# Per-part snapshots of the running expert counts for the tile layout of a routed mixture-of-experts block

A Trainium2 kernel in raw Bass, reviewed for correctness before it was run.

## The reference

~~~python
import numpy as np
import jax
import jax.numpy as jnp
def _softmax(x, axis=-1):
    return jax.nn.softmax(x, axis=axis)
def _gelu(x):
    return jax.nn.gelu(x, approximate=True)
def _silu(x):
    return jax.nn.silu(x)
def _sigmoid(x):
    return jax.nn.sigmoid(x)
def _layernorm(x, axis=-1, eps=1e-05):
    m = jnp.mean(x, axis=axis, keepdims=True)
    v = jnp.var(x, axis=axis, keepdims=True)
    return (x - m) / jnp.sqrt(v + eps)
def _scatter_add(tgt, idx, src, axis=0):
    return tgt.at[idx].add(src)
def _segment_sum(src, seg, n):
    return jax.ops.segment_sum(src, seg, n)
kernel_name = 'mk_seq_preln_d1_jaxref_r4_531247'
def setup_inputs(seed: int=0):
    np.random.seed(seed)
    _w = jnp.asarray
    def _L0_attn_setup():
        import jax, jax.numpy as jnp
        import numpy as np
        D_MODEL = 256
        NHEAD = 16
        HEAD_DIM = D_MODEL // NHEAD
        key = jax.random.key(seed)
        ks = jax.random.split(key, 5)
        s = 1.0 / np.sqrt(D_MODEL)
        x = jax.random.normal(ks[0], (4, 512, D_MODEL), dtype=jnp.float32)
        W_qkv = jax.random.uniform(ks[1], (D_MODEL, 3 * D_MODEL), jnp.float32, -s, s)
        b_qkv = jax.random.uniform(ks[2], (3 * D_MODEL,), jnp.float32, -s, s)
        W_out = jax.random.uniform(ks[3], (D_MODEL, D_MODEL), jnp.float32, -s, s)
        b_out = jax.random.uniform(ks[4], (D_MODEL,), jnp.float32, -s, s)
        return {'x': x, 'W_qkv': W_qkv, 'b_qkv': b_qkv, 'W_out': W_out, 'b_out': b_out}
    _L0_attn_in = _L0_attn_setup()
    def _L0_ffn_setup():
        import jax, jax.numpy as jnp
        import numpy as np
        B, L, D, H, E, TOP_K = (4, 512, 256, 1024, 8, 2)
        LN_EPS = 1e-05
        key = jax.random.key(seed)
        ks = jax.random.split(key, 8)
        x = jax.random.normal(ks[0], (B, L, D), dtype=jnp.float32)
        gate_w = jax.random.normal(ks[1], (D, E), dtype=jnp.float32) / np.sqrt(D)
        w1 = jax.random.normal(ks[2], (E, D, H), dtype=jnp.float32) / np.sqrt(D)
        b1 = jnp.zeros((E, H), dtype=jnp.float32)
        w2 = jax.random.normal(ks[3], (E, H, D), dtype=jnp.float32) / np.sqrt(H)
        b2 = jnp.zeros((E, D), dtype=jnp.float32)
        gamma = jnp.ones((D,), dtype=jnp.float32)
        beta = jnp.zeros((D,), dtype=jnp.float32)
        return {'x': x, 'gate_w': gate_w, 'w1': w1, 'b1': b1, 'w2': w2, 'b2': b2, 'gamma': gamma, 'beta': beta}
    _L0_ffn_in = _L0_ffn_setup()
    _d = {'L0_attn_x': _L0_attn_in['x'], 'L0_attn_W_qkv': _L0_attn_in['W_qkv'], 'L0_attn_b_qkv': _L0_attn_in['b_qkv'], 'L0_attn_W_out': _L0_attn_in['W_out'], 'L0_attn_b_out': _L0_attn_in['b_out'], 'L0_ffn_gate_w': _L0_ffn_in['gate_w'], 'L0_ffn_w1': _L0_ffn_in['w1'], 'L0_ffn_b1': _L0_ffn_in['b1'], 'L0_ffn_w2': _L0_ffn_in['w2'], 'L0_ffn_b2': _L0_ffn_in['b2'], 'L0_ffn_gamma': _L0_ffn_in['gamma'], 'L0_ffn_beta': _L0_ffn_in['beta']}
    _x0 = _d['L0_attn_x']
    _d['L0_attn_x'] = jax.random.normal(jax.random.fold_in(jax.random.key(seed), 1), (8, 512, 256), dtype=_x0.dtype)
    del _x0
    return _d
def reference(L0_attn_x, L0_attn_W_qkv, L0_attn_b_qkv, L0_attn_W_out, L0_attn_b_out, L0_ffn_gate_w, L0_ffn_w1, L0_ffn_b1, L0_ffn_w2, L0_ffn_b2, L0_ffn_gamma, L0_ffn_beta):
    def _L0_attn_ref(x, W_qkv, b_qkv, W_out, b_out):
        import jax, jax.numpy as jnp
        import numpy as np
        D_MODEL = 256
        NHEAD = 16
        HEAD_DIM = D_MODEL // NHEAD
        B, S, _ = x.shape
        scale = HEAD_DIM ** (-0.5)
        qkv = x @ W_qkv + b_qkv
        qkv = qkv.reshape(B, S, 3, NHEAD, HEAD_DIM)
        q = qkv[:, :, 0].transpose(0, 2, 1, 3)
        k = qkv[:, :, 1].transpose(0, 2, 1, 3)
        v = qkv[:, :, 2].transpose(0, 2, 1, 3)
        scores = jnp.einsum('bhqd,bhkd->bhqk', q, k) * scale
        causal = jnp.triu(jnp.ones((S, S), dtype=bool), k=1)
        scores = jnp.where(causal[None, None], -jnp.inf, scores)
        attn = jax.nn.softmax(scores, axis=-1)
        out = jnp.einsum('bhqk,bhkd->bhqd', attn, v)
        out = out.transpose(0, 2, 1, 3).reshape(B, S, D_MODEL)
        return out @ W_out + b_out
    def _L0_ffn_ref(x, gate_w, w1, b1, w2, b2, gamma, beta):
        import jax, jax.numpy as jnp
        import numpy as np
        B, L, D, H, E, TOP_K = (4, 512, 256, 1024, 8, 2)
        LN_EPS = 1e-05
        residual = x
        mu = jnp.mean(x, axis=-1, keepdims=True)
        var = jnp.mean(jnp.square(x - mu), axis=-1, keepdims=True)
        xn = (x - mu) * jax.lax.rsqrt(var + LN_EPS) * gamma + beta
        probs = jax.nn.softmax(jnp.einsum('bld,de->ble', xn, gate_w), axis=-1)
        w, idx = jax.lax.top_k(probs, TOP_K)
        w = w / jnp.sum(w, axis=-1, keepdims=True)
        cw = jnp.sum(w[..., None] * jax.nn.one_hot(idx, E, dtype=x.dtype), axis=2)
        h = jax.nn.gelu(jnp.einsum('bld,edh->eblh', xn, w1) + b1[:, None, None, :], approximate=False)
        out_e = jnp.einsum('eblh,ehd->ebld', h, w2) + b2[:, None, None, :]
        output = jnp.einsum('ble,ebld->bld', cw, out_e)
        return output + residual
    x = L0_attn_x
    x = x + _L0_attn_ref(_layernorm(x, axis=-1), L0_attn_W_qkv, L0_attn_b_qkv, L0_attn_W_out, L0_attn_b_out)
    x = x + _L0_ffn_ref(_layernorm(x, axis=-1), L0_ffn_gate_w, L0_ffn_w1, L0_ffn_b1, L0_ffn_w2, L0_ffn_b2, L0_ffn_gamma, L0_ffn_beta)
    return x
_drawn_inputs = setup_inputs
def setup_inputs(seed=0):
    import zlib
    import numpy as np
    out = dict(_drawn_inputs(seed))
    spreads = {'L0_ffn_b1': (0.0, 0.314),
     'L0_ffn_b2': (0.0, 0.1),
     'L0_ffn_gamma': (1.0, 0.2),
     'L0_ffn_beta': (0.0, 0.1)}
    factors = {}
    for name, (base, spread) in spreads.items():
        noise = np.random.default_rng([zlib.crc32(name.encode()), seed]).standard_normal(out[name].shape)
        drawn = base * np.exp(spread * noise) if base else spread * noise
        out[name] = jnp.asarray(drawn.astype(out[name].dtype))
    for name, factor in factors.items():
        out[name] = (out[name] * factor).astype(out[name].dtype)
    return out
~~~

## The kernel before

This version failed with a data race:

~~~text
RaceCondition: Single-core race (core 0)
READ(arena) without proper synchronization with prior op WRITE(arena) which is DVE instruction #797, but this READ is only synchronized with DVE instructions through #796.
Prior Instruction I-23696 : DVE TensorScalarPtr wait:S[vector_steps]>=380 out=[dt.float32@arena_set+1816:[[20440, 128], [1, 8]]] in=[dt.float32@arena_set+1816:[[20440, 128], [1, 8]], 1, dt.float32@arena_set+20276:[[20440, 128], [1, 8]]] op0=AluOpType.mult reverse0=False op1=AluOpType.add reverse1=False apply_transpose=False is_tensor_scalar_addr=False is_scalar_tensor_tensor=True is_tensor_tensor_scan=False negate_second_output=False  update:S[counted]++1
Current Instruction I-23697 : DVE TensorScalarPtr out=[dt.float32@arena_set+18676:[[20440, 128], [1, 8]]] in=[dt.float32@arena_set+2038:[[20440, 128], [1, 8]], -256, dt.float32@arena_set+1816:[[20440, 128], [1, 8]]] op0=AluOpType.mult reverse0=False op1=AluOpType.add reverse1=False apply_transpose=False is_tensor_scalar_addr=False is_scalar_tensor_tensor=True is_tensor_tensor_scan=False negate_second_output=False  update:S[vector_steps]++1
~~~

Parts that the change does not touch are left out, as marked.

~~~python
import math
from contextlib import ExitStack
import concourse.bass as bass
import concourse.mybir as mybir
ALU = mybir.AluOpType
ACT = mybir.ActivationFunctionType
AX = mybir.AxisListType
F32 = mybir.dt.float32
F16 = mybir.dt.float16
BF16 = mybir.dt.bfloat16
I32 = mybir.dt.int32
P = 128
NEG = -1.0e30
EPS = 1e-5
class Area:
    def __init__(self, base, start, end):
        self.base, self.at, self.end = base, start, end
    def take(self, words, dt=F32, **dims):
        a, self.at = self.at, self.at + words
        assert self.at <= self.end, (self.at, self.end)
        v = self.base[:, a:a + words]
        if dt != F32:
# ... lines 23 to 41 left out
def build(nc, t):
    B, T, D = t["L0_attn_x"].shape
    E, _, F = t["L0_ffn_w1"].shape
    HD = 16
    H = D // HD
    SCALE = HD ** -0.5
    KC = D // P
    FC = F // P
    TT = T // P
    NT = B * TT
    N = B * T
    HG = 4
    NG = H // HG
    UNITS = B * NG
    TOPK = 2
    TILE = 256
    TC = TILE // P
    TILES = N * TOPK // TILE + E - 1
    SC = TILES * TC
    LOCAL = N // P
    assert N <= 4096
    ROW = D + E
    PAIR, HALF_ROWS = 2, P // 2
    HQ = HG // PAIR
    STACK, TOPS = 3 * HD, 2
    BITS, SHIFT = 11, 13
    EW = 2 * KC * F
    HALF = EW // 4
    LATE = 2
    MIDDLE = range(2, E - LATE)
    EARLY = B
    PARTS = []
    for batches in (B // 2, B * 3 // 4, B):
        full = -((E * (TILE - 1) - batches * T * TOPK) // TILE) if batches < B else TILES
        first_tile = sum(n for _, n, _ in PARTS)
        PARTS.append((batches, full - first_tile, first_tile))
    PART_OF = [i for i, (_, n, _) in enumerate(PARTS) for _ in range(n)]
    LAST_PART = len(PARTS) - 1
    ctx = ExitStack()
    with ctx:
        sems = {}
        def sem(name):
            if name not in sems:
                sems[name] = ctx.enter_context(nc.semaphore(name))
            return sems[name]
        def dram(name, shape, dt):
            return nc.dram_tensor(name, shape, dt).ap()
        qk_dram = dram("qk_parts", (2, B, H, 3, HD, T), F16)
        v_dram = dram("v_rows", (B, T, H, 2 * HD), F32)
        o_dram = dram("weighed_values", (2, P, T), F32)
        inverse_dram = dram("inverse_sums", (2, HG, T), F32)
        rows_dram = dram("token_rows", (N + P, ROW), F32)
        acc_dram = t["out"]
        slots_dram = dram("slot_tokens", (E * N, 1), I32)
        late_dram = dram("late_weights", (6, P, 2, HALF), F16)
        weights = ctx.enter_context(nc.sbuf_tensor("weights", [P, E * EW], F32))
        WORDS = 20440
        arena = ctx.enter_context(nc.sbuf_tensor("arena", [P, WORDS], F32))
        banks = ctx.enter_context(nc.psum_tensor("banks", [P, 8, 512], F32))
        keep = Area(arena, 0, 3040)
        ident = keep.take(P)
        ident_h = keep.take(P // 2, F16)
        mask_b = keep.take(P // 2, BF16)
        upper_b = keep.take(P // 2, BF16)
        ones_b = keep.take(P // 2, BF16)
        prefer = keep.take(E)
        gamma = keep.take(D)
        beta = keep.take(D)
        b_out = keep.take(D)
        w_out = keep.take(KC * D, k=KC, n=D)
        gate_w = keep.take(KC * E, k=KC, e=E)
        iota_16 = keep.take(P // 2, F16)
        token_of = keep.take(NT, I32)
        spare_row = keep.take(LOCAL, I32)
        running = keep.take(E)
        b1_sb = keep.take(E * FC, e=E, c=FC)
        stat = keep.take(32)
        tops = keep.take(2 * E, m=2, e=E)
        qk_stat = keep.take(24)
        tile_f = keep.take(TILES)
        tile_of = keep.take(TILES, I32)
        taken = keep.take(E)
        slot_token = [keep.take(n * TC + LOCAL, I32) for _, n, _ in PARTS]
        b1_now = [keep.take(FC) for _ in range(2)]
        share = keep.take(TC * E, c=TC, e=E)
        weight = [keep.take(TC) for _ in range(2)]
        weight_u = [keep.take(TC) for _ in range(2)]
        HEAD = keep.at
        S_TOP, S_SCALE, S_TMP, S_UNDO = stat[:, 0:8], stat[:, 8:12], stat[:, 16:24], stat[:, 24:28]
        UNDO_1, UNDO_2 = stat[:, 28:29], stat[:, 29:30]
        SCALE_W = [S_SCALE[:, 0:1], S_SCALE[:, 1:2]]
        SCALE_X, SCALE_H = S_SCALE[:, 2:3], S_SCALE[:, 3:4]
        Q_OWN, Q_ALL, Q_TMP, Q_SCALE, Q_UNDO = (qk_stat[:, a:a + n] for a, n in ((0, 4), (4, 4), (8, 4), (12, 2), (14, 2)))
        EXP_SCALE = qk_stat[:, 16:17]
        a2 = Area(arena, HEAD, WORDS)
        lent = Area(weights, (E - LATE) * EW, E * EW)
        stacks = [[a2.take(HQ * T // 2, F16, h=HQ, t=T) for _ in range(2)] for _ in range(4)]
        q_st, k_st = [pair[0] for pair in stacks], [pair[1] for pair in stacks]
        STACKS_END = a2.at
        PT_AT, PT_LEN = (0, 640, 1024, 512), TT * (TT + 1) // 2 * P
        p_T = [area.take(HG * PT_LEN, h=HG, c=PT_LEN) for area in (lent, a2)]
        v_one = [area.take(TT * HG * 2 * HD, t=TT, h=HG, d=2 * HD) for area in (lent, a2)]
        LENT = -(-(HG * PT_LEN + TT * HG * 2 * HD) // HALF)
        assert LENT == late_dram.shape[0] and LENT * HALF == 3 * EW // 2
        o_raw = a2.take(T)
        o_dense = [a2.take(T) for _ in range(KC)]
        o_inverse = [a2.take(T) for _ in range(KC)]
        sums = [a2.take(HG * TT) for _ in range(2)]
        turned = a2.take(KC * T, k=KC, t=T)
        x2 = a2.take(TT * D, t=TT, d=D)
        rows = a2.take(TT * D, t=TT, d=D)
        W_AT = a2.at
        w_parts = a2.take(EW // 4, F16, s=2, w=F)
        w_high, w_low = w_parts[:, 0, :], w_parts[:, 1, :]
        w_raw = a2.take(HALF)
        W_END = a2.at
        top = [a2.take(HG * TT, j=PAIR, h=HQ, t=TT) for _ in range(2)]
        top_small = a2.take(HG * TT, j=PAIR, h=HQ, t=TT)
        top_part = a2.take(TOPS * HG * TT // 2, F16, s=TOPS, j=PAIR, h=HQ, t=TT)
        top_T = a2.take(P // 2, F16)
        moments = a2.take(TT * 6, t=TT, s=6)
        mean_var = a2.take(TT * 2, t=TT, s=2)
        newton = [a2.take(2 * TT, n=2, t=TT) for _ in range(3)]
        shift = a2.take(2 * TT, n=2, t=TT)
        one_more = a2.take(TT)
        logit = a2.take(TT * E, t=TT, e=E)
        g1, g2 = a2.take(TT * E, t=TT, e=E), a2.take(TT * E, t=TT, e=E)
        first, second, gap, one, share_1 = (a2.take(TT) for _ in range(5))
        choice = a2.take(TT * TOPK * E, t=TT, k=TOPK, e=E)
        orders = a2.take(TT * TOPK, t=TT, k=TOPK)
        chosen = a2.take(TT * E // 2, BF16, t=TT, e=E)
        before = a2.take(TT * E, t=TT, e=E)
        by_choice = a2.take(TT * TOPK * E, t=TT, k=TOPK, e=E)
        rank, chunk, row_base, slot_at = (a2.take(TT * TOPK, dt, t=TT, k=TOPK) for dt in (F32, I32, F32, F32))
        slot_index = [a2.take(TT * TOPK, I32, t=TT, k=TOPK) for _ in range(2)]
        counts = a2.take((TT + 1) * E)
        shares = a2.take(TT * E, t=TT, e=E)
        a1 = Area(weights, MIDDLE.start * EW, MIDDLE.stop * EW)
        x_in = [a1.take(TT * D, t=TT, d=D) for _ in range(4)]
        x_norm = [a1.take(TT * D, t=TT, d=D) for _ in range(2)]
        x_T = [a1.take(KC * T, k=KC, t=T) for _ in range(2)]
        w_qkv = a1.take(KC * 3 * D, k=KC, n=3 * D)
        b_qk = a1.take(2 * KC)
        b_v = a1.take(D)
        qk_full = [a1.take(T) for _ in range(2)]
        qk_part = [a1.take(2 * T // 2, F16, s=2, t=T) for _ in range(2 * KC)]
        v_out = a1.take(2 * TT * D, t=TT, h=H, d=2 * HD)
        moments_1 = [a1.take(2 * TT * 6, t=2 * TT, s=6) for _ in range(2)]
# ... lines 190 to 192 left out
        y = [a3.take(TC * D, c=TC, d=D) for _ in range(2)]
        left, tiles_int, first_chunk, source_chunk = (a3.take(E, dt) for dt in (F32, I32, I32, I32))
        tiles_e, ends, starts, ones_e, newly = (a3.take(E) for _ in range(5))
        ended = a3.take(max(n for _, n, _ in PARTS) * E, j=max(n for _, n, _ in PARTS), e=E)
        table = a3.take(2 * E * LOCAL, I32, e=E, c=2 * LOCAL)
        a4 = Area(arena, HEAD, STACKS_END)
        gathered = [a4.take(TC * ROW, c=TC, d=ROW) for _ in range(3)]
        assert a4.at <= HEAD + 2 * 2 * (HQ * T // 2)
        xt_high = [a4.take(KC * TILE // 2, F16, k=KC, s=TILE) for _ in range(2)]
        xt_low = [a4.take(KC * TILE // 2, F16, k=KC, s=TILE) for _ in range(2)]
        h_32 = [a4.take(2 * TILE, c=2, s=TILE) for _ in range(2)]
        a5 = Area(arena, STACKS_END, STACKS_END + HG * PT_LEN)
        h_high = a5.take(FC * TILE // 2, F16, c=FC, s=TILE)
        h_low = a5.take(FC * TILE // 2, F16, c=FC, s=TILE)
        b2_all = a5.take(E * D)
        weighed_b2 = [a5.take(TC * D, c=TC, d=D) for _ in range(2)]
# ... lines 209 to 214 left out
        W_SPLITS = len(splits)
        def place_of_piece(e_, m_, k_):
            return w_sb[:, e_, m_ * EW // 2 + k_ * HALF:m_ * EW // 2 + (k_ + 1) * HALF]
        UNIT = 48
        M_SLOTS = 5
        COMBOS = 5
        E_USES = [(j, ((h, 0, 0),)) if part == 0 else (j, ((h, 3, 0), (h, 1, P)))
                  for h in range(HQ) for part in range(2) for j in range(PAIR)]
        E_USES += [(j, ((0, 2, 0), (1, 2, 2 * P))) for j in range(PAIR)]
        W_ORDER = (0, 3, 1, 2)
        AHEAD = 2 * M_SLOTS + 2
# ... lines 226 to 228 left out
        for u in range(UNITS):
# ... lines 230 to 244 left out
            after = base + UNIT
            for i, kt in enumerate(W_ORDER):
                at(after + (6, 16, 24, 34)[i], "weigh", (u, kt))
            at(after + 41, "copy_o", u)
# ... lines 249 to 269 left out
        for b in range(B):
# ... lines 271 to 306 left out
            for tt in range(TT):
                at(base + 506 + 12 * tt, "place", (b, tt))
        for i, (batches, n, first_tile) in enumerate(PARTS):
            base = max(batches * NG * UNIT + 512, 392 + 32 * W_SPLITS + 20)
            for step in range(12):
                at(base + 3 * step, "lay_out", (i, step))
# ... lines 313 to 315 left out
        TILE_TICKS = 42
# ... lines 317 to 338 left out
        timetable = [(stage, n) for tick in sorted(table_of) for stage, n in table_of[tick]]
        place_of = {step: i for i, step in enumerate(timetable)}
        TURNS, O_BANK = (4, 5, 6), 7
        BANKS_A_UNIT = len(E_USES)
        TAKEN_BY = {"top_turn": "top_copy", "out_proj": "copy_out", "turn_x": "copy_x", "gate": "copy_gate",
# ... lines 344 to 354 left out
        LAST_COMBO = max(i for i, use in enumerate(uses) if use[0][0] == "combo")
        SIDE_BANKS = (5, O_BANK)
        before_use, last_in = {}, {}
        bank_of = [TURNS[number % 3] if number <= LAST_COMBO else SIDE_BANKS[(number - LAST_COMBO - 1) % 2]
                   for number in range(len(uses))]
        for number, use in enumerate(uses):
            before_use[number] = last_in.get(bank_of[number])
            last_in[bank_of[number]] = number
# ... lines 363 to 367 left out
        first_use = {}
        for number, use in enumerate(uses):
            first_use.setdefault(use[0], number)
        def turn_bank(number):
# ... lines 372 to 400 left out
        OPEN = B - 2
        opening = ((0,), (1,), (2,), (3, 4))
        together = [[0]] + [list(range(b, min(b + 2, B))) for b in range(1, B, 2)]
        group_of = {b: i for i, group in enumerate(together) for b in group}
        def tensor(pe):
            w = Once(pe)
# ... lines 407 to 551 left out
            def count(b):
                w.wait_ge(sem("chosen"), b + 1)
                bank = take_side("count", b)
                for tt in range(TT + 1):
                    terms = [(ones_b, s) for s in range(tt)] + ([(upper_b, tt)] if tt < TT else [])
                    for i, (which, s) in enumerate(terms):
                        m = pe.matmul(bank[:, tt * E:(tt + 1) * E], which, chosen[:, s, :],
                                      start=(i == 0), stop=(i == len(terms) - 1))
                m.then_inc(sem("side_made"), 1)
            def turn_tokens(j):
# ... lines 562 to 566 left out
                for k in range(KC):
                    for c in range(TC):
                        m = pe.transpose(banks[:, 0, k * TILE + c * P:k * TILE + (c + 1) * P],
                                         gathered[j % 3][:, c, k * P:(k + 1) * P], ident)
                m.then_inc(sem("x_turned_2"), 1)
# ... lines 572 to 574 left out
            def hidden(j, c2):
# ... lines 576 to 588 left out
                for c in range(2):
                    f = (2 * c2 + c) * P
                    terms = [(k, wp, xp) for k in range(KC) for wp, xp in ((0, xh), (0, xl), (1, xh))]
                    for i, (k, wp, xp) in enumerate(terms):
                        m = pe.matmul(bank[:, c * TILE:(c + 1) * TILE], w1[:, k, wp, f:f + P], xp[:, k, :],
                                      start=(i == 0), stop=(i == len(terms) - 1))
                m.then_inc(sem("hidden"), 1)
            def expert_out(j, pair):
# ... lines 597 to 603 left out
                for c in range(TC):
                    for f in (2 * pair, 2 * pair + 1):
                        for i, (hp, wp) in enumerate(((h_high, 0), (h_high, 1), (h_low, 0))):
                            m = pe.matmul(bank[:, c * D:(c + 1) * D], hp[:, f, c * P:(c + 1) * P],
                                          w2[:, f // (FC // 2), wp, f % (FC // 2), :],
# ... lines 609 to 643 left out
        def scalar(act):
# ... lines 645 to 756 left out
            def copy_count(b):
                w.wait_ge(sem("side_made"), side_made("count", b))
                if b > 0:
                    w.wait_ge(sem("counted"), b)
                act.copy(counts, side_bank("count", b)[:, 0:(TT + 1) * E]).then_inc(sem("act_freed"), 1)
            def high_weights(i, e_, m_, k_):
# ... lines 763 to 779 left out
            def gelu(j, c2):
# ... lines 781 to 785 left out
                for c in range(2):
                    m = act.activation(h_32[r % 2][:, c, :], banks[:, 1 + c2, c * TILE:(c + 1) * TILE], ACT.Gelu,
                                       bias=b1_now[j % 2][:, 2 * c2 + c:2 * c2 + c + 1], scale=UNDO_1)
                m.then_inc(sem("gelu"), 1)
# ... lines 790 to 846 left out
        def vector(v):
# ... lines 848 to 851 left out
            def numbers():
                w.wait_ge(sem("consts"), 1)
                v.tensor_copy(iota_16, b_out[:, 0:P].bitcast(I32))
                v.memset(running, 0.0)
                v.tensor_copy(prefer, b_out[:, P:P + E].bitcast(I32)).then_inc(sem("numbers"), 1)
            def rsqrt_step(step, s, y_, u_):
                if step == 0:
                    return v.tensor_scalar(y_.bitcast(I32), s.bitcast(I32), 1, None, ALU.logical_shift_right)
                if step == 1:
                    return v.tensor_scalar(y_.bitcast(I32), y_.bitcast(I32), -1.0, float(0x5F3759DF), ALU.mult, ALU.add)
                if step % 3 == 2:
                    return v.scalar_tensor_tensor(u_, y_, -0.5, y_, ALU.mult, ALU.mult)
# ... lines 864 to 866 left out
            def know_rows(i):
# ... lines 868 to 870 left out
                if i >= 2:
                    w.wait_ge(sem("normed"), together[i - 2][-1] + 1)
                for g_, b in enumerate(group):
                    w.wait_ge(sem(f"x_in{b % 4}"), 16 * (b // 4 + 1))
                    for tt in range(TT):
# ... lines 876 to 899 left out
            def qk_scales_2():
                w.wait_ge(sem("qk_all"), 1)
                exponent, up = Q_TMP[:, 0:2].bitcast(I32), Q_TMP[:, 2:4].bitcast(I32)
                m = own.mark(v.scalar_tensor_tensor(Q_OWN[:, 0:2], Q_ALL[:, 0:2], float(D), Q_ALL[:, 2:4], ALU.mult,
                                                    ALU.add))
                w.wait_ge(own.sem, m)
# ... lines 906 to 908 left out
                w.wait_ge(own.sem, m)
                own.mark(v.tensor_scalar(up, exponent, -1.0, float(2 * 127 + BITS), ALU.mult, ALU.add))
                m = own.mark(v.tensor_scalar(exponent, exponent, float(-BITS), None, ALU.add))
                w.wait_ge(own.sem, m)
                own.mark(v.tensor_scalar(Q_SCALE.bitcast(I32), up, 23, None, ALU.logical_shift_left))
# ... lines 914 to 951 left out
            def find_scales_2():
                w.wait_ge(sem("all_tops"), 1)
                root = math.ceil(math.sqrt(D))
                m = own.mark(v.scalar_tensor_tensor(S_TOP[:, 2:3], S_TOP[:, 2:3], float(root), S_TOP[:, 3:4],
                                                    ALU.mult, ALU.add))
                w.wait_ge(own.sem, m)
                m = own.mark(v.scalar_tensor_tensor(S_TOP[:, 3:4], S_TOP[:, 2:3], float(D), S_TOP[:, 0:1],
                                                    ALU.mult, ALU.mult))
                w.wait_ge(own.sem, m)
# ... lines 961 to 968 left out
                own.mark(v.tensor_scalar(S_TMP[:, 4:8].bitcast(I32), S_TMP[:, 0:4].bitcast(I32), -1.0,
                                         float(127 * 2 + 14), ALU.mult, ALU.add))
                m = own.mark(v.tensor_scalar(S_TMP[:, 0:4].bitcast(I32), S_TMP[:, 0:4].bitcast(I32), -14.0, None, ALU.add))
                w.wait_ge(own.sem, m)
# ... lines 973 to 1011 left out
            def rsqrt(b, step):
                s1, s2 = newton[0][:, 0, :], newton[0][:, 1, :]
                w.wait_ge(own.sem, norm_at[0])
                if step == 0:
                    norm_at[0] = own.mark(v.tensor_scalar(s1, mean_var[:, :, 1], EPS, None, ALU.add))
                elif step == 1:
                    norm_at[0] = own.mark(v.scalar_tensor_tensor(s2, s1, EPS, mean_var[:, :, 1], ALU.mult, ALU.add))
                else:
                    if step == 2 and b > 0:
                        w.wait_ge(sem("summed"), b)
                    norm_at[0] = own.mark(rsqrt_step(step - 2, *newton))
            def shifts(b):
                w.wait_ge(own.sem, norm_at[0])
                v.scalar_tensor_tensor(shift, mean_var[:, :, 0].unsqueeze(1).broadcast_to([P, 2, TT]), -1.0, newton[1],
                                       ALU.mult, ALU.mult)
                v.tensor_scalar(one_more, newton[1][:, 0, :], 1.0, None, ALU.add).then_inc(sem("shifts"), 1)
            def gamma_last(b):
                w.wait_ge(sem("rows_scaled"), b + 1)
                m = own.mark(v.tensor_tensor(rows, rows, over_tiles(gamma), ALU.mult))
                w.wait_ge(own.sem, m)
                v.tensor_tensor(rows, rows, over_tiles(beta), ALU.add).then_inc(sem("beta_added"), 1)
            choose_at = [0]
            def choose(b, step):
                k, part = divmod(step, 6)
                top_, src, pick, order = (first, second)[k], (logit, g2)[k], choice[:, :, k, :], orders[:, :, k]
                if step == 0:
                    w.wait_ge(*side_out("gate", b))
                else:
                    w.wait_ge(own.sem, choose_at[0])
                if part == 0:
                    i = v.tensor_reduce(top_, src, AX.X, ALU.max)
                elif part == 1:
                    i = both(g1, src, column(top_, E), ALU.is_ge)
                elif part == 2:
                    i = both(g1, g1, over_tiles(prefer), ALU.mult)
                elif part == 3:
                    i = v.tensor_reduce(order, g1, AX.X, ALU.max)
                elif part == 4:
                    i = both(pick, g1, column(order, E), ALU.is_equal)
                else:
                    i = v.scalar_tensor_tensor(g2, pick, -3.0e38, logit, ALU.mult, ALU.add)
                choose_at[0] = own.mark(i)
            def gate_gap(b):
                w.wait_ge(own.sem, choose_at[0])
                both(gap, second, first, ALU.subtract).then_inc(sem("gap"), 1)
            def gate_weights(b, step):
                if step == 0:
                    w.wait_ge(sem("gate_exp"), b + 1)
                    i = v.tensor_scalar(one, gap, 1.0, None, ALU.add)
                else:
                    w.wait_ge(own.sem, choose_at[0])
                    if step == 1:
                        i = v.reciprocal(share_1, one)
                    elif step == 2:
                        i = both(gap, gap, share_1, ALU.mult)
                    elif step == 3:
                        i = both(g1, choice[:, :, 0, :], column(share_1, E), ALU.mult)
                    elif step == 4:
                        i = both(g2, choice[:, :, 1, :], column(gap, E), ALU.mult)
                    elif step == 5:
                        if b > 0:
                            w.wait_ge(sem("shares_out"), 16 * b)
                        both(shares, g1, g2, ALU.add).then_inc(sem("shares"), 1)
                        return
                choose_at[0] = own.mark(i)
            route_at = [0]
            picked_at = [0]
            def mark_chosen(b):
                w.wait_ge(own.sem, picked_at[0])
                if b > 0:
                    w.wait_ge(sem("side_made"), side_made("count", b - 1))
                both(chosen, choice[:, :, 0, :], choice[:, :, 1, :], ALU.add).then_inc(sem("chosen"), 1)
            def rank_of(b, step):
                if step > 0:
                    w.wait_ge(own.sem, route_at[0])
                if step == 0:
                    w.wait_ge(*side_out("count", b))
                    if b > 0:
                        w.wait_ge(sem("counted"), b)
                    else:
                        w.wait_ge(sem("numbers"), 1)
                    m = own.mark(both(before, counts[:, 0:TT * E].rearrange("p (t e) -> p t e", e=E), over_tiles(running),
                                      ALU.add))
                    route_at[0] = m
                    w.wait_ge(own.sem, m)
                    both(running, running, counts[:, TT * E:(TT + 1) * E], ALU.add).then_inc(sem("counted"), 1)
                    return
                if step == 1:
                    own.mark(v.tensor_scalar(row_base, orders, float(-N), float(E * N), ALU.mult, ALU.add))
                    i = v.tensor_tensor(by_choice, choice, before.unsqueeze(2).broadcast_to([P, TT, TOPK, E]), ALU.mult)
                elif step == 2:
                    i = v.tensor_reduce(rank, by_choice, AX.X, ALU.add)
                elif step == 3:
                    own.mark(v.scalar_tensor_tensor(slot_at, rank, float(LOCAL), row_base, ALU.mult, ALU.add))
                    i = v.tensor_copy(chunk, rank)
                elif step == 4:
                    i = v.tensor_scalar(chunk, chunk, P.bit_length() - 1, None, ALU.logical_shift_right)
                else:
                    if b >= 2:
                        w.wait_ge(sem(f"placed{b % 2}"), 16 * TT * TOPK * (b // 2))
                    v.scalar_tensor_tensor(slot_index[b % 2], chunk, float(1 - P * LOCAL), slot_at, ALU.mult,
                                           ALU.add).then_inc(sem("slots_known"), 1)
                    return
                route_at[0] = own.mark(i)
            def low_weights(i, e_, m_, k_):
                w.wait_ge(sem("w_high"), i + 1)
                if i > 0:
                    w.wait_ge(sem("w_stored"), 32 * i)
                v.scalar_tensor_tensor(w_low, w_raw if i < LENT else place_of_piece(e_, m_, k_), SCALE_W[m_], w_high,
                                       ALU.mult, ALU.subtract).then_inc(sem("w_low"), 1)
            laid_at, source_at = [0], [0]
            def lay_out(i, step):
                batches, n, first_tile = PARTS[i]
                own_tiles = tile_f[:, first_tile:first_tile + n]
                if step > 0:
                    w.wait_ge(own.sem, laid_at[0])
                if step == 0:
                    w.wait_ge(sem("counted"), batches)
                    w.wait_ge(sem("w_stored"), 32 * W_SPLITS)
                    if i == 0:
                        own.mark(v.memset(ones_e, 1.0))
                        own.mark(v.tensor_copy(table, spare_row[:, 0:1].unsqueeze(2).broadcast_to([P, E, 2 * LOCAL])))
                        own.mark(v.memset(taken, 0.0))
                    if i == LAST_PART:
                        own.mark(v.tensor_copy(slot_token[i], spare_row[:, 0:1].broadcast_to([P, n * TC + LOCAL])))
                    m = own.mark(v.memset(newly, 0.0)) if i == 0 else laid_at[0]
                elif step == 1:
                    m = own.mark(v.scalar_tensor_tensor(left, taken, -float(TILE), running, ALU.mult, ALU.add))
                elif step == 2:
                    m = own.mark(v.tensor_scalar(tiles_int, left, float(TILE - 1 if i == LAST_PART else 0), None, ALU.add))
                elif step == 3:
                    m = own.mark(v.tensor_scalar(tiles_int, tiles_int, TILE.bit_length() - 1, None,
                                                 ALU.logical_shift_right))
                elif step == 4:
                    m = own.mark(v.tensor_copy(tiles_e, tiles_int))
                elif step == 5:
                    m = own.mark(v.tensor_tensor_scan(ends, ones_e, tiles_e, 0.0, ALU.mult, ALU.add))
                elif step == 6:
                    m = own.mark(v.tensor_tensor(starts, ends, tiles_e, ALU.subtract))
                elif step == 7:
                    own.mark(v.tensor_scalar(ends, ends, float(n), None, ALU.min))
                    m = own.mark(v.tensor_scalar(starts, starts, float(n), None, ALU.min))
                elif step == 8:
                    own.mark(v.tensor_scalar(first_chunk, starts, float(TC), None, ALU.mult))
                    own.mark(v.tensor_scalar(source_chunk, taken, float(TC), None, ALU.mult))
                    own.mark(v.tensor_tensor(newly, ends, starts, ALU.subtract))
                    m = own.mark(v.tensor_tensor(
                        ended[:, 0:n, :], iota_16[:, 0:n].unsqueeze(2).broadcast_to([P, n, E]),
                        ends.unsqueeze(1).broadcast_to([P, n, E]), ALU.is_ge))
                elif step == 9:
                    own.mark(v.tensor_tensor(taken, taken, newly, ALU.add))
                    m = own.mark(v.tensor_reduce(own_tiles, ended[:, 0:n, :], AX.X, ALU.add))
                elif step == 10:
                    m = own.mark(v.tensor_scalar(own_tiles, own_tiles, float(E - 1), None, ALU.min))
                elif step == 11:
                    m = own.mark(v.tensor_copy(tile_of[:, first_tile:first_tile + n], own_tiles))
                else:
                    return
                laid_at[0] = m
            def lay_slots(i):
                w.wait_ge(own.sem, laid_at[0])
                to = [v.value_load(first_chunk[0:1, e_:e_ + 1], min_val=0, max_val=PARTS[i][1] * TC) for e_ in range(E)]
                w.wait_ge(sem("table_in"), 16 * (i + 1))
                for e_ in range(E):
                    rows_from = table[:, e_, 0:LOCAL]
                    if i > 0:
                        start = v.value_load(source_chunk[0:1, e_:e_ + 1], min_val=0, max_val=LOCAL)
                        rows_from = table[:, e_, bass.ds(start, LOCAL)]
                    m = own.mark(v.tensor_copy(slot_token[i][:, bass.ds(to[e_], LOCAL)], rows_from))
                    w.wait_ge(own.sem, m)
                v.tensor_copy(left, ends).then_inc(sem("laid_out"), 1)
            def stage_bias(j):
                if j >= 2:
                    w.wait_ge(sem("gelu"), FC // 2 * (j - 1))
                w.wait_ge(sem("laid_out"), PART_OF[j] + 1)
                which = v.value_load(tile_of[0:1, j:j + 1], min_val=0, max_val=E - 1)
                v.tensor_copy(b1_now[j % 2], b1_sb.rearrange("p e c -> p (e c)")[:, bass.ds(which * FC, FC)]).then_inc(
                    sem("staged"), 1)
            def turn_low(j):
                s, g = j % 2, gathered[j % 3]
                w.wait_ge(sem("xt_high"), j + 1)
                v.scalar_tensor_tensor(xt_low[s], banks[:, 0, :].rearrange("p (k s) -> p k s", k=KC), SCALE_X, xt_high[s],
                                       ALU.mult, ALU.subtract).then_inc(sem("xt_low"), 1)
                w.wait_ge(sem(f"gathered{j % 3}"), 32 * (j // 3 + 1))
                if j >= 2:
                    w.wait_ge(sem("y_made"), j - 1)
                m = own.mark(v.scalar_tensor_tensor(
                    share, iota_16[:, 0:E].unsqueeze(1).broadcast_to([P, TC, E]), tile_f[:, j:j + 1], g[:, :, D:ROW],
                    ALU.is_equal, ALU.mult))
                w.wait_ge(own.sem, m)
                if j >= 2:
                    w.wait_ge(sem("b2_weighed"), j - 1)
                v.tensor_reduce(weight[s], share, AX.X, ALU.add).then_inc(sem("weight"), 1)
# ... lines 1205 to 1296 left out
        def gpsimd(g):
# ... lines 1298 to 1319 left out
            for s in range(4):
                g.memset(k_st[s], float(2 ** SHIFT))
            g.memset(v_out[:, :, :, HD:2 * HD], 1.0).then_inc(sem("memory_set"), 1)
            def top_split(u):
# ... lines 1324 to 1338 left out
            def place(b, tt):
                w.wait_ge(sem("slots_known"), b + 1)
                w.wait_ge(sem("spare_slots"), 16)
                for i, (batches, _, _) in enumerate(PARTS):
                    if b >= batches:
                        w.wait_ge(sem("table_in"), 16 * (i + 1))
                for k in range(TOPK):
# ... lines 1346 to 1361 left out
            def gather(j):
                batches = PARTS[PART_OF[j]][0]
                w.wait_ge(sem("laid_out"), PART_OF[j] + 1)
                w.wait_ge(sem("rows_out"), 16 * batches)
                w.wait_ge(sem("shares_out"), 16 * batches)
                if j >= 3:
                    w.wait_ge(sem("x_turned_2"), j - 2)
# ... lines 1369 to 1375 left out
            def slot_of(j, c):
                i = PART_OF[j]
                column = TC * (j - PARTS[i][2]) + c
                return slot_token[i][:, column:column + 1]
            def scatter(j):
                w.wait_ge(sem("y_made"), j + 1)
                w.wait_ge(sem("acc_out"), 16 * PARTS[PART_OF[j]][0])
                for c in range(TC):
                    if TC * j + c > 0:
# ... lines 1385 to 1417 left out
        def sync(sp):
# ... lines 1419 to 1436 left out
            sp.dma_start(rows_dram[N:N + P, D:ROW], rows[:, 1, 0:E]).then_inc(sem("spare_rows"), 16)
            for b in range(PARTS[0][0], B):
                sp.dma_start(rows_dram[b * T:(b + 1) * T, 0:D].rearrange("(t p) d -> p t d", p=P), rows).then_inc(
                    sem("spare_rows"), 16)
                sp.dma_start(rows_dram[b * T:(b + 1) * T, D:ROW].rearrange("(t p) e -> p t e", p=P),
                             rows[:, :, 0:E]).then_inc(sem("spare_rows"), 16)
            w.wait_ge(sem("spare_rows"), 32 * (B - PARTS[0][0] + 1))
            sp.dma_start(acc_dram[N:N + P, :], rows[:, 0, :]).then_inc(sem("spare_acc"), 16)
            def load_unit(u):
# ... lines 1446 to 1508 left out
            def store_weights(i, e_, m_, k_):
                w.wait_ge(sem("w_low"), i + 1)
                for s_, part in enumerate((w_high, w_low)):
                    to = late_dram[i, :, s_, :] if i < LENT else w_16[:, e_, m_, k_, s_, :]
                    sp.dma_start(to, part).then_inc(sem("w_stored"), 16)
# ... lines 1514 to 1521 left out
            def load_table(i):
                batches = PARTS[i][0]
                for half in range(2):
                    w.wait_ge(sem(f"placed{half}"), 16 * TT * TOPK * ((batches + 1 - half) // 2))
                if i > 0:
                    w.wait_ge(sem("laid_out"), i)
# ... lines 1528 to 1540 left out
            for b in range(B):
                for c in range(2 * KC):
# ... lines 1543 to 1548 left out
                    which, head = c // KC, (c % KC) * (P // HD)
                    for block, part in enumerate(((0, 1, 0), (0, 0, 1))[which]):
                        sp.dma_start(qk_dram[which, b, head:head + P // HD, block, :, :], qk_part[c][:, part, :]).then_inc(
                            sem(f"qk_store{c}"), 16)
# ... lines 1553 to 1605 left out
_INS = ["L0_attn_x", "L0_attn_W_qkv", "L0_attn_b_qkv", "L0_attn_W_out", "L0_attn_b_out", "L0_ffn_gate_w",
        "L0_ffn_w1", "L0_ffn_b1", "L0_ffn_w2", "L0_ffn_b2", "L0_ffn_gamma", "L0_ffn_beta"]
def kernel(**inputs):
# ... lines 1609 to 1613 left out
    for name in _INS:
        a = np.ascontiguousarray(inputs[name])
        arrays[f"in_{name}"] = a
        tensors[name] = nc.dram_tensor(f"in_{name}", a.shape, mybir.dt.from_np(a.dtype), kind="ExternalInput").ap()
    shape = inputs["L0_attn_x"].shape
    tokens, width = shape[0] * shape[1], shape[2]
    tensors["out"] = nc.dram_tensor("out", (tokens + P, width), F32, kind="ExternalOutput").ap()
# ... lines 1621 to 1624 left out
~~~

## The change

The tokens are routed batch by batch, and the expert tiles are laid out in three parts, after 4, 6 and 8 batches, so that expert work can begin before all routing is done. Each layout needs the expert counts as they stood at its own batch boundary. The vector engine therefore copies `running` into `so_far[i]` right after the last batch of part `i` is counted, and `lay_out` computes from that copy. `lay_out` waits for the copy's step number instead of for the `counted` semaphore.

~~~diff
--- before.py
+++ after.py
@@ -120,8 +120,9 @@
         qk_stat = keep.take(24)
         tile_f = keep.take(TILES)
         tile_of = keep.take(TILES, I32)
         taken = keep.take(E)
+        so_far = [keep.take(E) for _ in PARTS]
         slot_token = [keep.take(n * TC + LOCAL, I32) for _, n, _ in PARTS]
         b1_now = [keep.take(FC) for _ in range(2)]
         share = keep.take(TC * E, c=TC, e=E)
         weight = [keep.take(TC) for _ in range(2)]
@@ -1073,9 +1074,9 @@
                             w.wait_ge(sem("shares_out"), 16 * b)
                         both(shares, g1, g2, ALU.add).then_inc(sem("shares"), 1)
                         return
                 choose_at[0] = own.mark(i)
-            route_at = [0]
+            route_at, so_far_at = [0], {}
             picked_at = [0]
             def mark_chosen(b):
                 w.wait_ge(own.sem, picked_at[0])
                 if b > 0:
@@ -1094,8 +1095,13 @@
                                       ALU.add))
                     route_at[0] = m
                     w.wait_ge(own.sem, m)
                     both(running, running, counts[:, TT * E:(TT + 1) * E], ALU.add).then_inc(sem("counted"), 1)
+                    for i, (batches, _, _) in enumerate(PARTS):
+                        if batches == b + 1:
+                            w.wait_ge(sem("counted"), b + 1)
+                            route_at[0] = own.mark(v.tensor_copy(so_far[i], running))
+                            so_far_at[i] = route_at[0]
                     return
                 if step == 1:
                     own.mark(v.tensor_scalar(row_base, orders, float(-N), float(E * N), ALU.mult, ALU.add))
                     i = v.tensor_tensor(by_choice, choice, before.unsqueeze(2).broadcast_to([P, TT, TOPK, E]), ALU.mult)
@@ -1118,16 +1124,16 @@
                 if i > 0:
                     w.wait_ge(sem("w_stored"), 32 * i)
                 v.scalar_tensor_tensor(w_low, w_raw if i < LENT else place_of_piece(e_, m_, k_), SCALE_W[m_], w_high,
                                        ALU.mult, ALU.subtract).then_inc(sem("w_low"), 1)
-            laid_at, source_at = [0], [0]
+            laid_at = [0]
             def lay_out(i, step):
                 batches, n, first_tile = PARTS[i]
                 own_tiles = tile_f[:, first_tile:first_tile + n]
                 if step > 0:
                     w.wait_ge(own.sem, laid_at[0])
                 if step == 0:
-                    w.wait_ge(sem("counted"), batches)
+                    w.wait_ge(own.sem, so_far_at[i])
                     w.wait_ge(sem("w_stored"), 32 * W_SPLITS)
                     if i == 0:
                         own.mark(v.memset(ones_e, 1.0))
                         own.mark(v.tensor_copy(table, spare_row[:, 0:1].unsqueeze(2).broadcast_to([P, E, 2 * LOCAL])))
@@ -1135,9 +1141,9 @@
                     if i == LAST_PART:
                         own.mark(v.tensor_copy(slot_token[i], spare_row[:, 0:1].broadcast_to([P, n * TC + LOCAL])))
                     m = own.mark(v.memset(newly, 0.0)) if i == 0 else laid_at[0]
                 elif step == 1:
-                    m = own.mark(v.scalar_tensor_tensor(left, taken, -float(TILE), running, ALU.mult, ALU.add))
+                    m = own.mark(v.scalar_tensor_tensor(left, taken, -float(TILE), so_far[i], ALU.mult, ALU.add))
                 elif step == 2:
                     m = own.mark(v.tensor_scalar(tiles_int, left, float(TILE - 1 if i == LAST_PART else 0), None, ALU.add))
                 elif step == 3:
                     m = own.mark(v.tensor_scalar(tiles_int, tiles_int, TILE.bit_length() - 1, None,
~~~

## The check

The check is the build for the chip, then a run in the instruction-level simulator with its race detector on. The run must end, and the outputs must be finite and agree with the reference within bounds. The ways it can end:

A. it passes
B. a data race: two accesses to the same memory (SBUF, PSUM or DRAM) that nothing orders, a PSUM bank conflict among them
C. a semaphore race: a wait that different increments can meet, or an increment or clear that is not ordered with a wait and can change what the wait sees
D. deadlock or hang: instructions wait on each other for ever, whether the build finds the cycle, the simulator stops, or the run times out
E. NaN or inf turns up in an output or on the way
F. wrong values: finite, but they differ from the reference by more than the check allows
G. a read of memory that was never written or still holds another tile's data, or an access out of bounds
H. the build refuses the kernel: no space, an operand or instruction that the hardware rules do not allow, or a check of the builder such as low-precision accumulation
I. the chip stops the program with an error

## The review, before the run

**The reported race.** Address 1816 is `running` and 2038 is `taken`. The reader is `lay_out` step 1, directly behind the `running` update of a later batch. Waiting on `counted` for `batches` did not cover that later write, and the value would also have included tokens of a batch outside the part. A copy per part cures both problems, since later `rank_of` calls never write `so_far[i]`.

**Writing the snapshot.** `both(running, ...)` increments `counted`, then `w.wait_ge(sem("counted"), b + 1)` precedes the copy. Only this update raises `counted`, so b + 1 means batch b is in. The wait is needed: the Trainium skill's VectorE page says the pipeline drain does not make a same-engine read-after-write safe.

**Next write of `running`.** `rank_of(b+1, 0)` waits for the mark of its own `before`, which is later than the copy's mark. The write after the read is therefore ordered.

**Reading the snapshot.** Step 0 has `w.wait_ge(own.sem, so_far_at[i])`. Step 1 also waits for `laid_at[0]`, which for part 0 covers the memset of `taken`. Each `so_far[i]` is written once.

**Trace order.** `so_far_at[i]` must exist when `lay_out(i, 0)` is traced.
- Layouts start no earlier than `batches * NG * UNIT + 512`, that is 1280, 1664 and 2048; part 0 may start later because of `W_SPLITS`.
- `place` begins at `base + 506`, after all `rank_of` steps of its batch. If `base` is (b+1)·192, the first `place` of the boundary batch is at 1274, 1658 and 2042. Each is before its layout, so there is no missing key and no wait on a future mark.

**`route_at`.** It now holds the copy's mark, which is later than that of `before`. Step 1 is still safe.

**Space.** `keep` held 2260 words. Three `so_far` blocks of 8 make it 2284, under 3040. `a2` ends at 20316 + 24 = 20340, under 20440. `a3`, `a4` and `a5` shift with HEAD or W_AT and keep their sizes. `a5` needs exactly 5120 of 5120. The total SBUF allocation does not grow.

**Counts.** PARTS is (4, 9, 0), (6, 8, 9), (8, 22, 17).
- Eight experts leave at most 8·255 rows in partial tiles. Full tiles number at least 9 after 4 batches and 17 after 6, and 39 tiles bound the whole.
- `taken` never exceeds the full tiles of an earlier snapshot, so `left` stays non-negative.
- All ranks in a full tile belong to placed batches. `place` for b ≥ 4 waits for `table_in` of part 0, so the loaded table agrees with the snapshot.

**Slot copies.** `first_chunk` ≤ n·TC, plus LOCAL, fits `slot_token[i]`. `source_chunk` after 6 batches is at most 24, under LOCAL. Chunk 0 onward is covered by expert 0's 32 columns, so parts 0 and 1 need no preset.

**Reuse of `left` and `ends` across parts.** The last copy in `lay_slots` carries no own mark. Later batches' waits on later marks of the same in-order engine cover it before the next layout.

**Least trust.** The old run stopped at layout step 1, so later code has no result from that run.
- `table` is preset by the vector engine in `lay_out(0, 0)` and then written by the DMA in `load_table(0)`. The wait that orders them is not among the visible lines: `laid_out` is awaited only for i > 0. A missing wait there would be a data race.
- `place(4, 0)` blocks GpSimd until `table_in` reaches 16. If `load_table(0)` lies later in the timetable, Sync must reach it without needing later GpSimd work. The window looks like a few ticks.

Neither place is altered here, and nothing visible shows either to be wrong.

**Numerics.** The counts are small integers, exact in fp32, and the copy is exact.

Chances: A 68%, B 13%, C 2%, D 6%, E 1%, F 5%, G 3%, H 1%, I 1%.

Forecast: A

## The result

The version failed with a data race.

~~~text
RaceCondition: Single-core race (core 0)
WRITE(arena) without proper synchronization with prior op WRITE(arena) which is DVE instruction #794, but this WRITE is only synchronized with DVE instructions through #792. The current op is SDMA packets on HWDGE queue of SP (qSPDynamicHW) engines 0,1,2,3,4,5,6,7,8,9,10,11,12,13,14,15 (#649 on engine 0).
Prior Instruction I-23692 : DVE TensorCopy out=[dt.int32@arena_set+18948:[[20440, 128], [1, 512]]] in=[dt.int32@arena_set+1784:[[20440, 128], [0, 8], [0, 64]]]  update:S[vector_steps]++1
Current Instruction I-29208 :  SP DMACopy wait:S[placed1]>=256 out=[dt.int32@arena_set+18948:[[20440, 128], [64, 8], [1, 32]]] in=[dt.int32@slot_tokens_set:[[32, 128], [4096, 8], [1, 32]]] queue=qSPDynamicHW mode=Copy oob_is_err=True cce_op=AluOpType.bypass single_packet=False ant_dge_precooked=True  update:S[table_in]+=16
~~~

## The repair

A later version passed the same check. Against the failing version:

~~~diff
--- before.py
+++ after.py
@@ -1130,19 +1130,20 @@
                 batches, n, first_tile = PARTS[i]
                 own_tiles = tile_f[:, first_tile:first_tile + n]
                 if step > 0:
                     w.wait_ge(own.sem, laid_at[0])
                 if step == 0:
                     w.wait_ge(own.sem, so_far_at[i])
                     w.wait_ge(sem("w_stored"), 32 * W_SPLITS)
                     if i == 0:
                         own.mark(v.memset(ones_e, 1.0))
-                        own.mark(v.tensor_copy(table, spare_row[:, 0:1].unsqueeze(2).broadcast_to([P, E, 2 * LOCAL])))
+                        v.tensor_copy(table, spare_row[:, 0:1].unsqueeze(2).broadcast_to([P, E, 2 * LOCAL])).then_inc(
+                            sem("table_set"), 1)
                         own.mark(v.memset(taken, 0.0))
                     if i == LAST_PART:
                         own.mark(v.tensor_copy(slot_token[i], spare_row[:, 0:1].broadcast_to([P, n * TC + LOCAL])))
                     m = own.mark(v.memset(newly, 0.0)) if i == 0 else laid_at[0]
                 elif step == 1:
                     m = own.mark(v.scalar_tensor_tensor(left, taken, -float(TILE), so_far[i], ALU.mult, ALU.add))
                 elif step == 2:
                     m = own.mark(v.tensor_scalar(tiles_int, left, float(TILE - 1 if i == LAST_PART else 0), None, ALU.add))
                 elif step == 3:
@@ -1523,18 +1524,19 @@
                 sp.dma_start(w_16[:, e_, m_, k_, :, :], late_dram[i]).then_inc(sem("late_in"), 16)
             def load_again(b):
                 if b > 0:
                     w.wait_ge(sem("acc_out"), 16 * b)
                 sp.dma_start(x2, t["L0_attn_x"][b].rearrange("(t p) d -> p t d", p=P)).then_inc(sem("x_again"), 16)
             def load_table(i):
                 batches = PARTS[i][0]
                 for half in range(2):
                     w.wait_ge(sem(f"placed{half}"), 16 * TT * TOPK * ((batches + 1 - half) // 2))
+                w.wait_ge(sem("table_set"), 1)
                 if i > 0:
                     w.wait_ge(sem("laid_out"), i)
                 sp.dma_start(table[:, :, 0:LOCAL], slots_dram.rearrange("(e p c) o -> p e (c o)", e=E, p=P)).then_inc(
                     sem("table_in"), 16)
             def top_in(u):
                 if u > 0:
                     w.wait_ge(*side_out("top_turn", u))
                 else:
                     w.wait_ge(sem("first_top_copied"), 1)
~~~

## Which parts matter

Each of these was run through the same check:

- only the part of the repair at lines 1139 to 1139 (from `own.mark(v.tensor_copy(table, spare_row[:, 0:1].unsqueeze(2).broadcast`) of the failing version: failed with a data race, as before
- only the part of the repair at lines 1532 to 1532 (from `if i > 0:`) of the failing version: deadlocked ("DeadlockException: Deadlock detected! / simulate(): machine quiescent with 7 timeline(s) still parked — deadlock: /   core 0 I-20526: parked on SemWait { wait: SyncWait { sync_type: semaphore, id: 117, ant_name: Some("scored_T"), wait_mode: sem_ge_imm, wait_value: Some(313), wait_reg: None }, receive_overhead_ns: 8 }")

## Why

The fault is a missing order between two writers of `table`. The vector engine presets it in `lay_out(0, 0)`, and Sync loads over it in `load_table(0)`.

**The two accesses.** The prior instruction writes 512 int32 words from one word broadcast as [0, 8], [0, 64]. With E = 8 and LOCAL = 4096 / 128 = 32, that is `own.mark(v.tensor_copy(table, spare_row[:, 0:1].unsqueeze(2).broadcast_to([P, E, 2 * LOCAL])))`.

The current instruction writes [64, 8], [1, 32] at the same address. That is `sp.dma_start(table[:, :, 0:LOCAL], ...)`. It waits for `placed1` at 256. The code asks for 16 · 4 · 2 · ((batches + 1 − half) // 2), and for half 1 this is 256 at 4 batches, 384 at 6 and 512 at 8. So it is part 0.

**What Sync knew.** For i = 0 `load_table` waits only for the two `placed` semaphores, since `laid_out` is awaited under `if i > 0:`. The `placed` increments come from GpSimd's `place`, which waits for `slots_known` at b + 1. For the fourth batch that value comes from the `slot_index` instruction, the last step of `rank_of(3, ...)`. This orders Sync behind that vector instruction.

The table copy is later: in `lay_out(0, 0)` a `memset(ones_e, 1.0)` comes first, then the copy. The copy is #794, as in the message, so the memset is #793, and Sync is only synchronized through #792. The copy raised only `vector_steps`, for which `load_table` did not wait. `laid_out` could not have served part 0, because `lay_slots` raises it only after waiting for `table_in`.

**Relation to the change.** The snapshot code has nothing to do with this race. The table preset was the same before the change, and the change touches no line of `load_table`. The earlier run stopped at another race and never reported on this DMA. The snapshots remain in the version that passed, so they are not at fault.

**The repair.** It has two halves. The table copy now raises `table_set` instead of `vector_steps`, and `load_table` waits for `w.wait_ge(sem("table_set"), 1)`. The runs of parts show that both are needed:
- The increment alone failed with a data race as before, since no engine waited for it.
- The wait alone deadlocked. Nothing raises `table_set` then, so Sync stops in `load_table(0)`, before the DMA that raises `table_in`. In code order `lay_slots(0)` on the vector engine and `place` of batch 4 on GpSimd then wait for `table_in`.

The one parked wait that the deadlock message prints is on `scored_T` at 313. The code that raises and awaits `scored_T` is not printed, so how it hangs on the stopped engine is not settled.

**Cure or silencing.** It is a cure. The DMA cannot start until the preset is complete. Dropping `own.mark` from the copy is harmless to its later reader: `lay_slots` waits for `table_in`, and that DMA now follows `table_set`. This also covers the upper half of each expert's row, which in the lines shown only the preset writes and which parts 1 and 2 may read. For those parts `table_set` is already 1, and `laid_out` orders the reload behind the previous reads.

**Not settled.** No run shows whether the preset would ever land after the DMA, or what the outputs would be.

## On a chip

It could do harm: Trainium Architecture — The Big Picture says the engines run in parallel and synchronise only through semaphores, so a late preset could land on loaded entries and put the spare row in place of real tokens. By the code, `lay_slots` would then copy those entries into `slot_token`, and the tokens would miss their expert output. Whether the timing ever allows it was not run on a chip.

## The review in hindsight

The review found the right place and chose the wrong letter. It wrote of `table` that "`laid_out` is awaited only for i > 0. A missing wait there would be a data race", then set it aside with "Neither place is altered here, and nothing visible shows either to be wrong" and gave B 13%.

Being unaltered was taken as evidence of safety. The review had itself noted that the old run stopped at layout step 1, so this DMA had no result from that run.

Part of `load_table` was left out, so a further wait could not be excluded. Two visible facts still pointed to the race. `placed` leads back through `slots_known` to the last step of `rank_of(3, ...)`, which by the review's reading of the timetable is ahead of `lay_out(0, 0)`. And the table preset raises nothing but the vector engine's own step counter through `own.mark`, while the visible part of `load_table(0)` waits neither for that counter nor for anything that a later vector instruction raises.

Its reading of the snapshots was borne out: they stand unchanged in the version that passed.

## What to carry to other kernels

When a change cures a reported race, the code behind the point where the old run stopped has no result from that run, even where the change does not touch it. For a buffer that one engine presets and a DMA then overwrites, follow the DMA's waits back to the last instruction of the presetting engine that they cover, and compare it with the preset. Check the first trip separately where a wait stands under `if i > 0:`. A new semaphore needs its increment and its wait together: here one alone left the race, and the other alone deadlocked.
